# Three product slots in PSUM, with one shared bank for the next chunk's transposes, hidden sums and gates, and a new preparation schedule

A Trainium2 kernel in raw Bass, reviewed for correctness before it was run.

## The reference

~~~python
import numpy as np
import jax
import jax.numpy as jnp
def _softmax(x, axis=-1):
    return jax.nn.softmax(x, axis=axis)
def _gelu(x):
    return jax.nn.gelu(x, approximate=True)
def _silu(x):
    return jax.nn.silu(x)
def _sigmoid(x):
    return jax.nn.sigmoid(x)
def _layernorm(x, axis=-1, eps=1e-05):
    m = jnp.mean(x, axis=axis, keepdims=True)
    v = jnp.var(x, axis=axis, keepdims=True)
    return (x - m) / jnp.sqrt(v + eps)
def _scatter_add(tgt, idx, src, axis=0):
    return tgt.at[idx].add(src)
def _segment_sum(src, seg, n):
    return jax.ops.segment_sum(src, seg, n)
kernel_name = 'mk_rec_standalone_d1_rec_r8_a882db'
def setup_inputs(seed: int=0):
    np.random.seed(seed)
    _w = jnp.asarray
    def _rec_inputs():
        import jax
        import jax.numpy as jnp
        _rk = jax.random.key(seed)
        r_x = jax.random.randint(jax.random.fold_in(_rk, 1), (2048, 24), 0, 1000, jnp.int32)
        return r_x
    r_x = _rec_inputs()
    def _L0_rec_setup():
        import jax, jax.numpy as jnp
        import numpy as np
        B, F, E, VOCAB = (1024, 24, 32, 1000)
        RED = max(1, F // 8)
        I_IDX, J_IDX = np.triu_indices(F, k=1)
        P = len(I_IDX)
        OFFSETS = np.concatenate([[0], np.cumsum([VOCAB] * F)[:-1]]).astype(np.int64)
        D_IN = F * (F - 1) * E
        MLP1, MLP2 = (64, 32)
        BN_EPS = 1e-05
        def _bilinear(t, bl_W, bl_b):
            vi = t[:, I_IDX, :]
            vj = t[:, J_IDX, :]
            p = (jnp.einsum('bpe,pef->bpf', vi, bl_W) + bl_b) * vj
            return p.reshape(t.shape[0], -1)
        def _bn_relu(h, g, b):
            mu = h.mean(axis=0)
            var = ((h - mu) ** 2).mean(axis=0)
            return jax.nn.relu((h - mu) * jax.lax.rsqrt(var + BN_EPS) * g + b)
        key = jax.random.key(seed)
        ks = jax.random.split(key, 16)
        s = lambda *sh: 1.0 / np.sqrt(sh[-1])
        return {'x': jax.random.randint(ks[0], (B, F), 0, VOCAB, dtype=jnp.int64), 'emb': jax.random.normal(ks[1], (F * VOCAB + 1, E), jnp.float32) * 0.05, 'se_w1': jax.random.normal(ks[2], (RED, F), jnp.float32) * s(RED, F), 'se_w2': jax.random.normal(ks[3], (F, RED), jnp.float32) * s(F, RED), 'bl_W': jax.random.normal(ks[4], (P, E, E), jnp.float32) * s(P, E, E), 'bl_b': jax.random.normal(ks[5], (P, E), jnp.float32) * 0.01, 'w1': jax.random.normal(ks[6], (D_IN, MLP1), jnp.float32) * s(D_IN, MLP1), 'b1': jnp.zeros((MLP1,), jnp.float32), 'g1': jnp.ones((MLP1,), jnp.float32), 'be1': jnp.zeros((MLP1,), jnp.float32), 'w2': jax.random.normal(ks[7], (MLP1, MLP2), jnp.float32) * s(MLP1, MLP2), 'b2': jnp.zeros((MLP2,), jnp.float32), 'g2': jnp.ones((MLP2,), jnp.float32), 'be2': jnp.zeros((MLP2,), jnp.float32), 'w3': jax.random.normal(ks[8], (MLP2, 1), jnp.float32) * s(MLP2, 1), 'b3': jnp.zeros((1,), jnp.float32)}
    _L0_rec_all = _L0_rec_setup()
    _L0_rec_in = {k: v for k, v in _L0_rec_all.items() if k in ('emb', 'se_w1', 'se_w2', 'bl_W', 'bl_b', 'w1', 'b1', 'g1', 'be1', 'w2', 'b2', 'g2', 'be2', 'w3', 'b3')}
    del _L0_rec_all
    return {'r_x': r_x, 'L0_rec_emb': _L0_rec_in['emb'], 'L0_rec_se_w1': _L0_rec_in['se_w1'], 'L0_rec_se_w2': _L0_rec_in['se_w2'], 'L0_rec_bl_W': _L0_rec_in['bl_W'], 'L0_rec_bl_b': _L0_rec_in['bl_b'], 'L0_rec_w1': _L0_rec_in['w1'], 'L0_rec_b1': _L0_rec_in['b1'], 'L0_rec_g1': _L0_rec_in['g1'], 'L0_rec_be1': _L0_rec_in['be1'], 'L0_rec_w2': _L0_rec_in['w2'], 'L0_rec_b2': _L0_rec_in['b2'], 'L0_rec_g2': _L0_rec_in['g2'], 'L0_rec_be2': _L0_rec_in['be2'], 'L0_rec_w3': _L0_rec_in['w3'], 'L0_rec_b3': _L0_rec_in['b3']}
def reference(r_x, L0_rec_emb, L0_rec_se_w1, L0_rec_se_w2, L0_rec_bl_W, L0_rec_bl_b, L0_rec_w1, L0_rec_b1, L0_rec_g1, L0_rec_be1, L0_rec_w2, L0_rec_b2, L0_rec_g2, L0_rec_be2, L0_rec_w3, L0_rec_b3):
    import jax
    import jax.numpy as jnp
    def _L0_rec_ref(x, emb, se_w1, se_w2, bl_W, bl_b, w1, b1, g1, be1, w2, b2, g2, be2, w3, b3):
        import jax, jax.numpy as jnp
        import numpy as np
        B, F, E, VOCAB = (1024, 24, 32, 1000)
        RED = max(1, F // 8)
        I_IDX, J_IDX = np.triu_indices(F, k=1)
        P = len(I_IDX)
        OFFSETS = np.concatenate([[0], np.cumsum([VOCAB] * F)[:-1]]).astype(np.int64)
        D_IN = F * (F - 1) * E
        MLP1, MLP2 = (64, 32)
        BN_EPS = 1e-05
        def _bilinear(t, bl_W, bl_b):
            vi = t[:, I_IDX, :]
            vj = t[:, J_IDX, :]
            p = (jnp.einsum('bpe,pef->bpf', vi, bl_W) + bl_b) * vj
            return p.reshape(t.shape[0], -1)
        def _bn_relu(h, g, b):
            mu = h.mean(axis=0)
            var = ((h - mu) ** 2).mean(axis=0)
            return jax.nn.relu((h - mu) * jax.lax.rsqrt(var + BN_EPS) * g + b)
        idx = x + jnp.asarray(OFFSETS)[None, :]
        e = emb[idx]
        z = e.mean(axis=2)
        a = jax.nn.relu(z @ se_w1.T)
        A = jax.nn.relu(a @ se_w2.T)
        v = e * A[:, :, None]
        concat_p = jnp.concatenate([_bilinear(e, bl_W, bl_b), _bilinear(v, bl_W, bl_b)], axis=1)
        h = _bn_relu(concat_p @ w1 + b1, g1, be1)
        h = _bn_relu(h @ w2 + b2, g2, be2)
        out = (h @ w3 + b3).squeeze(1)
        return jax.nn.sigmoid(out)
    y = _L0_rec_ref(r_x, L0_rec_emb, L0_rec_se_w1, L0_rec_se_w2, L0_rec_bl_W, L0_rec_bl_b, L0_rec_w1, L0_rec_b1, L0_rec_g1, L0_rec_be1, L0_rec_w2, L0_rec_b2, L0_rec_g2, L0_rec_be2, L0_rec_w3, L0_rec_b3)
    return y
_drawn_inputs = setup_inputs
def setup_inputs(seed=0):
    import zlib
    import numpy as np
    out = dict(_drawn_inputs(seed))
    spreads = {'L0_rec_b1': (0.0, 0.8),
     'L0_rec_g1': (1.0, 0.2),
     'L0_rec_be1': (0.0, 0.1),
     'L0_rec_b2': (0.0, 0.8),
     'L0_rec_g2': (1.0, 0.2),
     'L0_rec_be2': (0.0, 0.1)}
    factors = {'L0_rec_se_w1': 8.0, 'L0_rec_se_w2': 8.0}
    for name, (base, spread) in spreads.items():
        noise = np.random.default_rng([zlib.crc32(name.encode()), seed]).standard_normal(out[name].shape)
        drawn = base * np.exp(spread * noise) if base else spread * noise
        out[name] = jnp.asarray(drawn.astype(out[name].dtype))
    for name, factor in factors.items():
        out[name] = (out[name] * factor).astype(out[name].dtype)
    return out
~~~

## The kernel before

This version passed the check below.

~~~python
from contextlib import ExitStack
import concourse.bass as bass
from concourse import mybir
F32 = mybir.dt.float32
F32R = mybir.dt.float32r
I32 = mybir.dt.int32
ALU = mybir.AluOpType
ACT = mybir.ActivationFunctionType
PARTS = 128
FIELDS_PER_BLOCK = 4
STACK_SLOTS = 6
Q_SLOTS = 3
W_PIECES = 4
MLP_PIECES = 2
CB = 512
BN_EPS = 1e-5
def plan_groups(F):
    nb = F // FIELDS_PER_BLOCK
    first = [i * F - i * (i + 1) // 2 for i in range(F)]
    def pair(i, j):
        return first[i] + j - i - 1
    groups, placed, tiles = [], [], 0
    for I in range(nb):
        i0, i1, i2, i3 = range(4 * I, 4 * I + 4)
        for i in (i0, i1, i3, i2):
            for J in range(I + 1, nb):
                for q in range(4):
                    placed.append((pair(i, 4 * J + q), tiles, q, len(groups)))
                groups.append((J, [(i, tiles)], True))
                tiles += 1
        for q, j in ((1, i1), (2, i2), (3, i3)):
            placed.append((pair(i0, j), tiles, q, len(groups)))
        placed.append((pair(i1, i3), tiles + 1, 0, len(groups)))
        groups.append((I, [(i0, tiles), (i1, tiles + 1)], False))
        placed.append((pair(i1, i2), tiles + 2, 2, len(groups)))
        placed.append((pair(i2, i3), tiles + 3, 3, len(groups)))
        groups.append((I, [(i1, tiles + 2), (i2, tiles + 3)], False))
        tiles += 4
    return groups, placed, tiles
def lay_out(F, E, bl_W, bl_b, w1, se_w1, se_w2, b1, g1, be1, b2, g2, be2, w3, b3):
    import numpy as np
    groups, placed, tiles = plan_groups(F)
    M1, M2 = w1.shape[1], w3.shape[0]
    R = se_w1.shape[0]
    pair_weights = np.zeros((E, 4 * tiles, E), bl_W.dtype)
    mlp_weights = np.zeros((4, E, len(groups), 2, M1), w1.dtype)
    biases = np.zeros((4, E, len(groups)), bl_b.dtype)
    w1_of_pair = w1.reshape(2, -1, E, M1)
    for p, tile, q, g in placed:
        pair_weights[:, 4 * tile + q, :] = bl_W[p]
        mlp_weights[q, :, g, :, :] = w1_of_pair[:, p].transpose(1, 0, 2)
        biases[q, :, g] = bl_b[p]
    down = np.repeat(se_w1.T.reshape(-1, 4, R).transpose(1, 0, 2), E, axis=0)
    up = np.zeros((4, E, F * E), se_w2.dtype)
    up[:, 0:R, :] = np.repeat(se_w2.T, E, axis=1)
    vectors1 = np.zeros((PARTS, 3), b1.dtype)
    vectors1[0:M1] = np.stack([b1, g1, be1], axis=1)
    vectors2 = np.zeros((M2, 5), b2.dtype)
    vectors2[:, 0:4] = np.stack([b2, g2, be2, w3[:, 0]], axis=1)
    vectors2[0, 4] = b3[0]
    return {"pair_weights": pair_weights.reshape(E, -1), "mlp_weights": mlp_weights.reshape(PARTS, -1),
            "biases": biases.reshape(PARTS, -1), "down": down.reshape(PARTS, -1), "up": up.reshape(PARTS, -1),
            "vectors1": vectors1, "vectors2": vectors2}
def build(nc, x, emb, w2, pair_weights, mlp_weights, biases, down, up, vectors1, vectors2, out):
    B, F = x.shape
    rows, E = emb.shape
    vocab = (rows - 1) // F
    M1, M2 = w2.shape
    NB = F // FIELDS_PER_BLOCK
    R = down.shape[1] // NB
    NCH = B // CB
    TB = CB // PARTS
    assert E * FIELDS_PER_BLOCK == PARTS and M1 == 64 and B % CB == 0
    groups, _, NT = plan_groups(F)
    NG = len(groups)
    users = list(dict.fromkeys(i for _, parts, _ in groups for i, _ in parts))
    slot_of = {i: k % STACK_SLOTS for k, i in enumerate(users)}
    per_slot = [len(users[s::STACK_SLOTS]) for s in range(STACK_SLOTS)]
    last_of_field = {i: max(g for g, (_, parts, _) in enumerate(groups) if i in [a for a, _ in parts]) for i in users}
    last_full_of_block = {J: max([g for g, (b, _, f) in enumerate(groups) if b == J and f], default=None)
                          for J in range(NB)}
    last_of_block = {J: max(g for g, (b, _, _) in enumerate(groups) if b == J) for J in range(NB)}
    first_of_block = {I: min(g for g, (_, parts, _) in enumerate(groups) if parts[0][0] // 4 == I) for I in range(NB)}
    with ExitStack() as ctx:
        def sb(name, shape, dt=F32):
            return ctx.enter_context(nc.sbuf_tensor(name, shape, dt))
        def ps(name, shape, dt=F32):
            return ctx.enter_context(nc.psum_tensor(name, shape, dt))
        def sem(name):
            return ctx.enter_context(nc.semaphore(name))
        pairW = sb("pairW", [PARTS, NT * PARTS], F32R)
        mlpW = sb("mlpW", [PARTS, NG, 2, M1])
        pair_bias = sb("pair_bias", [PARTS, NG])
        gate_down = sb("gate_down", [PARTS, NB, R])
        gate_up = sb("gate_up", [PARTS, F * E], F32R)
        ident = sb("ident", [PARTS, PARTS])
        fold = sb("fold", [PARTS, M1])
        w2s = sb("w2s", [M1, M2])
        vec1 = sb("vec1", [PARTS, 3])
        vec2 = sb("vec2", [M2, 5])
        w3s, b3s = vec2[:, 3:4], vec2[0:1, 4:5]
        EV_COLS = 2 * NB * CB
        work = sb("work", [PARTS, EV_COLS + B + Q_SLOTS * 2 * CB])
        raw = work[:, 0:NT * PARTS]
        EV = work[:, 0:EV_COLS].rearrange("p (s j b) -> p s j b", s=2, j=NB)
        H = work[:, EV_COLS:EV_COLS + B]
        Q = work[:, EV_COLS + B:EV_COLS + B + Q_SLOTS * 2 * CB].rearrange("p (k s b) -> p k s b", k=Q_SLOTS, s=2)
        EVnext = sb("EVnext", [PARTS, 2, NB, CB])
        HL = sb("HL", [PARTS, 2, 2, 2, CB], F32R)
        stack = sb("stack", [PARTS, STACK_SLOTS, 2, CB], F32R)
        nat = sb("nat", [PARTS, TB, F * E])
        a_stack = sb("a_stack", [PARTS, CB], F32R)
        up_raw = EVnext[:, 1, :, :].rearrange("p j b -> p (j b)")[:, 0:F * E]
        xs = sb("xs", [PARTS, B // PARTS, F], I32)
        field_base = sb("field_base", [PARTS, TB, F], I32)
        idx = sb("idx", [PARTS, TB, F], I32)
        stats1 = sb("stats1", [M1, NCH, 6])
        stats2 = sb("stats2", [M2, NCH, 6])
        bn = sb("bn", [M1, 2, 8])
        act1 = nat[0:M1, :, :].rearrange("p t c -> p (t c)")[:, 0:B]
        lin2 = EVnext[0:M2].rearrange("p s j b -> p (s j b)")[:, 0:B]
        act2 = EVnext[0:M2].rearrange("p s j b -> p (s j b)")[:, B:2 * B]
        probs = EVnext[0:1].rearrange("p s j b -> p (s j b)")[:, 2 * B:3 * B]
        Y = [ps(f"Y{k}", [PARTS, 2, CB]) for k in range(2)]
        acc = ps("acc", [PARTS, CB])
        T = [ps(f"T{k}", [PARTS, CB]) for k in range(2)]
        gate = ps("gate", [PARTS, CB])
        names = ("x_in base_done idx_done idx_seen ident_clear ident_done fold_ready a_clear up_in hi_up up_ready "
                 "down_in hi_w pairW_ready mlpW_in bias_in vectors_in t_done en_ready z_done a_ready a_split b_done vn_ready "
                 "hi_ready lo_ready y_done q_done q_free acc_free folded stat1 norm1 sd1 act1_done lin2_done lin2_ready "
                 "stat2 norm2 sd2 act2_done out_lin prob_done stored").split()
        S = {n: sem(n) for n in names}
        (x_in, base_done, idx_done, idx_seen, ident_clear, ident_done, fold_ready, a_clear, up_in, hi_up, up_ready,
         down_in, hi_w, pairW_ready, mlpW_in, bias_in, vectors_in, t_done, en_ready, z_done, a_ready, a_split, b_done, vn_ready,
         hi_ready, lo_ready, y_done, q_done, q_free, acc_free, folded, stat1, norm1, sd1, act1_done, lin2_done,
         lin2_ready, stat2, norm2, sd2, act2_done, out_lin, prob_done, stored) = [S[n] for n in names]
        w_in = [sem(f"w_in{k}") for k in range(W_PIECES)]
        gathered = [sem(f"gathered{J}") for J in range(NB)]
        ev_in = [sem(f"ev_in{J}") for J in range(NB)]
        stack_in = [sem(f"stack_in{s}") for s in range(STACK_SLOTS)]
        def stack_landed(i, n):
            return (n * per_slot[slot_of[i]] + users.index(i) // STACK_SLOTS + 1) * 64
        W_COLS = NT * PARTS // W_PIECES
        xv = x.rearrange("(t p) f -> p t f", p=PARTS)
        block = ctx.enter_context(nc.Block())
        @block.sync
        def _(sp):
            sp.dma_start(xs[:], xv).then_inc(x_in, 16)
            sp.dma_start(up_raw, up).then_inc(up_in, 16)
            for k in range(W_PIECES):
                for q in range(4):
                    sp.dma_start(raw[q * E:(q + 1) * E, k * W_COLS:(k + 1) * W_COLS],
                                 pair_weights[:, k * W_COLS:(k + 1) * W_COLS]).then_inc(w_in[k], 16)
            sp.dma_start(gate_down[:].rearrange("p j r -> p (j r)"), down).then_inc(down_in, 16)
            sp.dma_start(pair_bias[:], biases).then_inc(bias_in, 16)
            mlpW_rows = mlpW[:].rearrange("p g a m -> p (g a m)")
            for k in range(MLP_PIECES):
                cols = slice(k * NG * 2 * M1 // MLP_PIECES, (k + 1) * NG * 2 * M1 // MLP_PIECES)
                sp.dma_start(mlpW_rows[:, cols], mlp_weights[:, cols]).then_inc(mlpW_in, 16)
            sp.dma_start(vec1[:], vectors1).then_inc(vectors_in, 16)
            sp.dma_start(vec2[:], vectors2).then_inc(vectors_in, 16)
            sp.dma_start(w2s[:], w2).then_inc(vectors_in, 16)
            def value(v):
                return v if isinstance(v, int) else sp.to_reg(v)
            def swap(J, n):
                landed = value(n * 32 + 16)
                split = value(n * (2 * NB) + 2 * J + 2)
                read = value(n * NG + (last_full_of_block[J] or 0) + 1)
                sp.wait_ge(ev_in[J], landed)
                if J >= 1:
                    sp.wait_ge(lo_ready, split)
                if last_full_of_block[J] is not None:
                    sp.wait_ge(q_done, read)
                sp.dma_start(EV[0:E, :, J, :], EV[3 * E:4 * E, :, J, :]).then_inc(ev_in[J], 16)
            def feed(n, is_first):
                def take(J):
                    made = value(n * NB + J + 1)
                    read = value((n - 1) * NG + last_of_block[J] + 1)
                    sp.wait_ge(vn_ready, made)
                    if not is_first:
                        sp.wait_ge(q_done, read)
                    sp.dma_start(EV[:, :, J, :], EVnext[:, :, J, :]).then_inc(ev_in[J], 16)
                def build_stack(i):
                    I, r, slot = i // 4, i % 4, slot_of[i]
                    split = value(n * (2 * NB) + 2 * I + 2)
                    sharing = users[slot::STACK_SLOTS]
                    k = sharing.index(i)
                    if k:
                        through = value(n * NG + last_of_field[sharing[k - 1]] + 1)
                    elif not is_first:
                        through = value((n - 1) * NG + last_of_field[sharing[-1]] + 1)
                    sp.wait_ge(lo_ready, split)
                    if k or not is_first:
                        sp.wait_ge(y_done, through)
                    for q in range(4):
                        sp.dma_start(stack[q * E:(q + 1) * E, slot, :, :].bitcast(F32),
                                     HL[r * E:(r + 1) * E, I % 2, :, q % 2, :].bitcast(F32)).then_inc(stack_in[slot], 16)
                if is_first:
                    sp.wait_ge(pairW_ready, W_PIECES)
                take(1)
                build_stack(users[0])
                for J in range(2, NB):
                    take(J)
                build_stack(users[1])
                take(0)
                swap(0, n)
                for k, i in enumerate(users[2:]):
                    if k % 4 == 0 and i > 4:
                        swap(i // 4, n)
                    build_stack(i)
            feed(0, True)
            with sp.Fori(1, NCH) as n:
                feed(n, False)
            sp.wait_ge(prob_done, NCH)
            sp.dma_start(out.rearrange("(o b) -> o b", o=1), probs).then_inc(stored, 16)
            sp.wait_ge(stored, 16)
        @block.gpsimd
        def _(pool):
            nc.gpsimd.iota(field_base[:], pattern=[[0, TB], [vocab, F]], base=0, channel_multiplier=0
                           ).then_inc(base_done, 1)
            pool.wait_ge(ident_clear, 1)
            nc.gpsimd.affine_select(out=ident[:], in_=ident[:], compare_op=ALU.not_equal, fill=1.0, base=0,
                                    pattern=[[-1, PARTS]], channel_multiplier=1).then_inc(ident_done, 1)
            pool.wait_ge(base_done, 1)
            pool.wait_ge(x_in, 16)
            def gather(n, is_first):
                if not is_first:
                    for J in range(NB):
                        pool.wait_ge(gathered[J], n * (16 * FIELDS_PER_BLOCK * TB))
                    pool.wait_ge(t_done, n * NB)
                nc.gpsimd.tensor_tensor(idx[:], xs[:, bass.ds(n * TB, TB), :], field_base[:], ALU.add
                                        ).then_inc(idx_done, 1)
                pool.wait_ge(idx_done, n + 1)
                pool.sem_inc(idx_seen, 1)
                for J in range(NB):
                    for t in range(TB):
                        for f in range(FIELDS_PER_BLOCK * J, FIELDS_PER_BLOCK * (J + 1)):
                            nc.gpsimd.indirect_dma_start(
                                nat[:, t, f * E:(f + 1) * E], None, emb,
                                bass.IndirectOffsetOnAxis(ap=idx[:, t, f:f + 1], axis=0)).then_inc(gathered[J], 16)
            gather(0, True)
            with pool.Fori(1, NCH) as n:
                gather(n, False)
        PREP_T = 47
        PREP_Z = 49
        PREP_B = 55
        PREP_S = 67
        SPLIT_AT = {3: 1, 20: 2, 38: 3, 47: 4, 63: 5}
        @block.tensor
        def _(pe):
            def transpose_block(J, n, is_first):
                pe.wait_ge(gathered[J], (n + 1) * (16 * FIELDS_PER_BLOCK * TB))
                if J >= 2:
                    pe.wait_ge(en_ready, n * NB + J - 1)
                elif not is_first:
                    pe.wait_ge(vn_ready, n * NB + J - 1)
                for t in range(TB):
                    mm = nc.tensor.transpose(T[J % 2][:, t * PARTS:(t + 1) * PARTS],
                                             nat[:, t, J * PARTS:(J + 1) * PARTS], ident[:])
                mm.then_inc(t_done, 1)
            def gate_hidden(J, n, is_first):
                pe.wait_ge(en_ready, n * NB + J + 1)
                if J == 0 and not is_first:
                    pe.wait_ge(a_ready, n)
                mm = nc.tensor.matmul(gate[0:R, :], gate_down[:, J, :], EVnext[:, 0, J, :],
                                      start=(J == 0), stop=(J == NB - 1))
                if J == NB - 1:
                    mm.then_inc(z_done, 1)
            def gate_block(J, n):
                if J == 0:
                    pe.wait_ge(a_split, 2 * n + 2)
                if J >= 2:
                    pe.wait_ge(vn_ready, n * NB + J - 1)
                nc.tensor.matmul(T[J % 2][:], gate_up[:, J * PARTS:(J + 1) * PARTS], a_stack[:],
                                 start=True, stop=True).then_inc(b_done, 1)
            def products(g, n, is_first=False):
                _, parts, _ = groups[g]
                for i, _ in parts:
                    pe.wait_ge(stack_in[slot_of[i]], stack_landed(i, n))
                if not is_first:
                    pe.wait_ge(q_done, n * NG + g - 1)
                for s in range(2):
                    for k, (i, tile) in enumerate(parts):
                        mm = nc.tensor.matmul(Y[g % 2][:, s, :], pairW[:, tile * PARTS:(tile + 1) * PARTS],
                                              stack[:, slot_of[i], s, :],
                                              start=(k == 0), stop=(k == len(parts) - 1))
                mm.then_inc(y_done, 1)
            def contract(g, n):
                pe.wait_ge(q_done, n * NG + g + 1)
                if g == 0:
                    pe.wait_ge(acc_free, n + 1)
                for s in range(2):
                    mm = nc.tensor.matmul(acc[s * M1:(s + 1) * M1, :], mlpW[:, g, s, :], Q[:, g % Q_SLOTS, s, :],
                                          start=(g == 0), stop=(g == NG - 1))
                mm.then_inc(q_free, 1)
            def chunk(n, prepare):
                for g in range(NG):
                    if g + 2 < NG:
                        products(g + 2, n)
                    elif prepare:
                        products(g + 2 - NG, n + 1)
                    contract(g, n)
                    if prepare:
                        if PREP_T <= g < PREP_T + NB:
                            transpose_block(g - PREP_T, n + 1, False)
                        if PREP_Z <= g < PREP_Z + NB:
                            gate_hidden(g - PREP_Z, n + 1, False)
                        if PREP_B <= g < PREP_B + NB:
                            gate_block(g - PREP_B, n + 1)
            pe.sem_inc(q_free, Q_SLOTS)
            pe.sem_inc(acc_free, 1)
            pe.wait_ge(ident_done, 1)
            pe.wait_ge(down_in, 16)
            for J in range(NB):
                transpose_block(J, 0, True)
                if J:
                    gate_hidden(J - 1, 0, True)
            gate_hidden(NB - 1, 0, True)
            pe.wait_ge(up_ready, 2)
            for J in range(NB):
                gate_block(J, 0)
            pe.wait_ge(pairW_ready, W_PIECES)
            pe.wait_ge(mlpW_in, 16 * MLP_PIECES)
            products(0, 0, True)
            products(1, 0, True)
            with pe.Fori(0, NCH - 1) as n:
                chunk(n, True)
            chunk(NCH - 1, False)
            banks = [Y[n // 2][:, n % 2, :] for n in range(NCH)]
            pe.wait_ge(acc_free, NCH + 1)
            pe.wait_ge(fold_ready, 2)
            pe.wait_ge(vectors_in, 16 * 3)
            for n in range(NCH):
                nc.tensor.matmul(banks[n][0:M1, :], fold[:], H[:, n * CB:(n + 1) * CB],
                                 start=True, stop=True).then_inc(folded, 1)
            for n in range(NCH):
                pe.wait_ge(act1_done, n + 1)
                nc.tensor.matmul(banks[n][0:M2, :], w2s[:], act1[:, n * CB:(n + 1) * CB],
                                 start=True, stop=True).then_inc(lin2_done, 1)
            for n in range(NCH):
                pe.wait_ge(act2_done, n + 1)
                nc.tensor.matmul(banks[n][0:1, :], w3s, act2[:, n * CB:(n + 1) * CB],
                                 start=True, stop=True).then_inc(out_lin, 1)
        @block.scalar
        def _(act):
            act.wait_ge(up_in, 16)
            nc.scalar.copy(gate_up[:], up_raw).then_inc(hi_up, 1)
            for k in range(W_PIECES):
                act.wait_ge(w_in[k], 16 * 4)
                nc.scalar.copy(pairW[:, k * W_COLS:(k + 1) * W_COLS], raw[:, k * W_COLS:(k + 1) * W_COLS]
                               ).then_inc(hi_w, 1)
            def en(J, n, is_first):
                act.wait_ge(t_done, n * NB + J + 1)
                if not is_first:
                    act.wait_ge(ev_in[J], n * 32 - 16)
                    if J == 0:
                        act.wait_ge(lo_ready, (n - 1) * (2 * NB) + 2)
                nc.scalar.copy(EVnext[:, 0, J, :], T[J % 2][:]).then_inc(en_ready, 1)
            def hidden(n, is_first):
                act.wait_ge(z_done, n + 1)
                if is_first:
                    act.wait_ge(pairW_ready, W_PIECES)
                    act.wait_ge(a_clear, 1)
                else:
                    act.wait_ge(b_done, n * NB)
                for q in range(2):
                    nc.scalar.activation(a_stack[q * E:q * E + R, :], gate[0:R, :], ACT.Relu, scale=1.0 / E)
                nc.scalar.activation(H[0:R, bass.ds(n * CB, CB)], gate[0:R, :], ACT.Relu, scale=1.0 / E
                                     ).then_inc(a_ready, 1)
            def high(J, n):
                if J == 1:
                    act.wait_ge(y_done, n * NG + 1)
                elif J >= 2:
                    for i in users:
                        if i // 4 == J - 2:
                            act.wait_ge(stack_in[slot_of[i]], stack_landed(i, n))
                if J == 0:
                    act.wait_ge(en_ready, n * NB + J + 1)
                    nc.scalar.copy(HL[:, J % 2, 0, 0, :], EVnext[:, 0, J, :]).then_inc(hi_ready, 1)
                    act.wait_ge(vn_ready, n * NB + J + 1)
                    nc.scalar.copy(HL[:, J % 2, 1, 0, :], EVnext[:, 1, J, :]).then_inc(hi_ready, 1)
                else:
                    act.wait_ge(ev_in[J], n * 32 + 16)
                    for s in range(2):
                        nc.scalar.copy(HL[:, J % 2, s, 0, :], EV[:, s, J, :]).then_inc(hi_ready, 1)
            def chunk(n, prepare):
                for g in range(NG):
                    if g in SPLIT_AT:
                        high(SPLIT_AT[g], n)
                    if prepare:
                        if PREP_T <= g < PREP_T + NB:
                            en(g - PREP_T, n + 1, False)
                        if g == PREP_Z + NB:
                            hidden(n + 1, False)
                        if g == PREP_S:
                            for i in users:
                                if i // 4 == NB - 2:
                                    act.wait_ge(stack_in[slot_of[i]], stack_landed(i, n))
                            high(0, n + 1)
                act.wait_ge(q_free, n * NG + NG + Q_SLOTS)
                nc.scalar.activation(H[:, bass.ds(n * CB, CB)], acc[:], ACT.Identity, bias=vec1[:, 0:1]
                                     ).then_inc(acc_free, 1)
            for J in range(NB):
                en(J, 0, True)
            hidden(0, True)
            high(0, 0)
            act.wait_ge(vectors_in, 16 * 3)
            with act.Fori(0, NCH - 1) as n:
                chunk(n, True)
            chunk(NCH - 1, False)
            banks = [Y[n // 2][:, n % 2, :] for n in range(NCH)]
            for layer, (stat, sd, width) in enumerate(((stat1, sd1, M1), (stat2, sd2, M2))):
                act.wait_ge(stat, NCH + 2)
                nc.scalar.activation(bn[0:width, layer, 3:4], bn[0:width, layer, 2:3], ACT.Sqrt).then_inc(sd, 1)
                if layer == 0:
                    act.wait_ge(norm1, 4)
                    for n in range(NCH):
                        nc.scalar.activation(act1[:, n * CB:(n + 1) * CB], banks[n][0:M1, :], ACT.Relu,
                                             scale=bn[0:M1, 0, 5:6], bias=bn[0:M1, 0, 7:8]).then_inc(act1_done, 1)
                else:
                    act.wait_ge(norm2, 4)
                    for n in range(NCH):
                        nc.scalar.activation(act2[:, n * CB:(n + 1) * CB], lin2[:, n * CB:(n + 1) * CB], ACT.Relu,
                                             scale=bn[0:M2, 1, 5:6], bias=bn[0:M2, 1, 7:8]).then_inc(act2_done, 1)
            for n in range(NCH):
                act.wait_ge(out_lin, n + 1)
                nc.scalar.activation(probs[:, n * CB:(n + 1) * CB], banks[n][0:1, :], ACT.Sigmoid, bias=b3s
                                     ).then_inc(prob_done, 1)
        @block.vector
        def _(dve):
            nc.vector.memset(ident[:], 0.0).then_inc(ident_clear, 1)
            nc.vector.memset(a_stack[:].bitcast(F32), 0.0).then_inc(a_clear, 1)
            dve.wait_ge(ident_done, 1)
            for a in range(2):
                nc.vector.tensor_copy(fold[a * M1:(a + 1) * M1, :], ident[a * M1:(a + 1) * M1, a * M1:(a + 1) * M1]
                                      ).then_inc(fold_ready, 1)
            dve.wait_ge(hi_up, 1)
            for q in (1, 3):
                rows = gate_up[q * E:(q + 1) * E, :]
                nc.vector.tensor_tensor(rows, up_raw[q * E:(q + 1) * E, :], rows.bitcast(F32), ALU.subtract
                                        ).then_inc(up_ready, 1)
            for k in range(W_PIECES):
                dve.wait_ge(hi_w, k + 1)
                cols = pairW[2 * E:4 * E, k * W_COLS:(k + 1) * W_COLS]
                nc.vector.tensor_tensor(cols, raw[2 * E:4 * E, k * W_COLS:(k + 1) * W_COLS], cols.bitcast(F32),
                                        ALU.subtract).then_inc(pairW_ready, 1)
            def split_hidden(n):
                dve.wait_ge(a_ready, n + 1)
                for q in (2, 3):
                    nc.vector.tensor_tensor(a_stack[q * E:q * E + R, :], H[0:R, bass.ds(n * CB, CB)],
                                            a_stack[0:R, :].bitcast(F32), ALU.subtract).then_inc(a_split, 1)
            def v(J, n):
                dve.wait_ge(b_done, n * NB + J + 1)
                nc.vector.scalar_tensor_tensor(out=EVnext[:, 1, J, :], in0=T[J % 2][:], scalar=0.0,
                                               in1=EVnext[:, 0, J, :], op0=ALU.max, op1=ALU.mult
                                               ).then_inc(vn_ready, 1)
            def low(J, n):
                whole = EVnext if J == 0 else EV
                for s in range(2):
                    dve.wait_ge(hi_ready, n * (2 * NB) + 2 * J + s + 1)
                    nc.vector.tensor_tensor(HL[:, J % 2, s, 1, :], whole[:, s, J, :],
                                            HL[:, J % 2, s, 0, :].bitcast(F32), ALU.subtract).then_inc(lo_ready, 1)
            def multiply(g, n):
                J, _, full = groups[g]
                if full and g == min(k for k, (b, _, f) in enumerate(groups) if b == J and f):
                    dve.wait_ge(ev_in[J], n * 32 + 16)
                elif not full and g == last_of_block[J] - 1:
                    dve.wait_ge(ev_in[J], n * 32 + 32)
                dve.wait_ge(y_done, n * NG + g + 1)
                dve.wait_ge(q_free, n * NG + g + 1)
                nc.vector.scalar_tensor_tensor(out=Q[:, g % Q_SLOTS, :, :], in0=Y[g % 2][:], scalar=pair_bias[:, g:g + 1],
                                               in1=EV[:, :, J, :], op0=ALU.add, op1=ALU.mult).then_inc(q_done, 1)
            def chunk(n, prepare):
                for g in range(NG):
                    if g in SPLIT_AT:
                        low(SPLIT_AT[g], n)
                    multiply(g, n)
                    if prepare:
                        if g == PREP_B - 1:
                            split_hidden(n + 1)
                        if PREP_B < g <= PREP_B + NB:
                            v(g - PREP_B - 1, n + 1)
                        if g == PREP_S:
                            low(0, n + 1)
            split_hidden(0)
            for J in range(NB):
                v(J, 0)
            low(0, 0)
            dve.wait_ge(bias_in, 16)
            with dve.Fori(0, NCH - 1) as n:
                chunk(n, True)
            chunk(NCH - 1, False)
            banks = [Y[n // 2][:, n % 2, :] for n in range(NCH)]
            dve.wait_ge(vectors_in, 16 * 3)
            for layer, (stat, sd, norm, stats, vec, width) in enumerate((
                    (stat1, sd1, norm1, stats1, vec1, M1), (stat2, sd2, norm2, stats2, vec2, M2))):
                for n in range(NCH):
                    if layer == 0:
                        dve.wait_ge(folded, n + 1)
                        nc.vector.bn_stats(stats[:, n, :], banks[n][0:M1, :]).then_inc(stat, 1)
                    else:
                        dve.wait_ge(lin2_done, n + 1)
                        nc.vector.tensor_scalar(lin2[:, n * CB:(n + 1) * CB], banks[n][0:M2, :], vec2[:, 0:1], None,
                                                ALU.add).then_inc(lin2_ready, 1)
                        dve.wait_ge(lin2_ready, n + 1)
                        nc.vector.bn_stats(stats[:, n, :], lin2[:, n * CB:(n + 1) * CB]).then_inc(stat, 1)
                col = [bn[0:width, layer, k:k + 1] for k in range(8)]
                dve.wait_ge(stat, NCH)
                nc.vector.bn_aggr(bn[0:width, layer, 0:2], stats[:].rearrange("p n k -> p (n k)")).then_inc(stat, 1)
                dve.wait_ge(stat, NCH + 1)
                nc.vector.tensor_scalar(col[2], col[1], BN_EPS, None, ALU.add).then_inc(stat, 1)
                dve.wait_ge(sd, 1)
                nc.vector.reciprocal(col[4], col[3]).then_inc(norm, 1)
                dve.wait_ge(norm, 1)
                nc.vector.tensor_tensor(col[5], col[4], vec[0:width, 1:2], ALU.mult).then_inc(norm, 1)
                dve.wait_ge(norm, 2)
                nc.vector.tensor_tensor(col[6], col[5], col[0], ALU.mult).then_inc(norm, 1)
                dve.wait_ge(norm, 3)
                nc.vector.tensor_tensor(col[7], vec[0:width, 2:3], col[6], ALU.subtract).then_inc(norm, 1)
_PLACED = ["pair_weights", "mlp_weights", "biases", "down", "up", "vectors1", "vectors2"]
def kernel(**inputs):
    import numpy as np
    import concourse.bacc as bacc
    from concourse.bass_utils import run_bass_kernel_spmd
    nc = bacc.Bacc("TRN2", target_bir_lowering=False, num_devices=1)
    given = {name.removeprefix("L0_rec_"): np.asarray(a) for name, a in inputs.items()}
    F, E = given["r_x"].shape[1], given["emb"].shape[1]
    placed = lay_out(F, E, *[given[n] for n in ("bl_W", "bl_b", "w1", "se_w1", "se_w2", "b1", "g1", "be1",
                                                "b2", "g2", "be2", "w3", "b3")])
    arrays, args = {}, []
    for name, a in [("x", given["r_x"]), ("emb", given["emb"]), ("w2", given["w2"])] + [(n, placed[n]) for n in _PLACED]:
        a = np.ascontiguousarray(a)
        arrays[f"in_{name}"] = a
        args.append(nc.dram_tensor(f"in_{name}", a.shape, mybir.dt.from_np(a.dtype), kind="ExternalInput").ap())
    out = nc.dram_tensor("out_prob", (arrays["in_x"].shape[0],), F32, kind="ExternalOutput").ap()
    build(nc, *args, out)
    r = run_bass_kernel_spmd(nc, [arrays], core_ids=[0])
    return r.results[0]["out_prob"]
~~~

## The change

The change gives the pair products a third PSUM slot, so that TensorE can run three groups ahead of VectorE's multiply. To pay for it, the two transpose banks and the separate gate bank become one bank `T`, which carries the next chunk's transposes, then its hidden sums, then its gates one at a time. The first chunk is prepared before any product runs, so its hidden sums and gates borrow the idle `Y` banks. The preparation steps are spread over new group numbers to suit the single bank.

~~~diff
--- before.py
+++ after.py
@@ -9,8 +9,9 @@
 PARTS = 128
 FIELDS_PER_BLOCK = 4
 STACK_SLOTS = 6
 Q_SLOTS = 3
+Y_SLOTS = 3
 W_PIECES = 4
 MLP_PIECES = 2
 CB = 512
 BN_EPS = 1e-5
@@ -120,12 +121,13 @@
         act1 = nat[0:M1, :, :].rearrange("p t c -> p (t c)")[:, 0:B]
         lin2 = EVnext[0:M2].rearrange("p s j b -> p (s j b)")[:, 0:B]
         act2 = EVnext[0:M2].rearrange("p s j b -> p (s j b)")[:, B:2 * B]
         probs = EVnext[0:1].rearrange("p s j b -> p (s j b)")[:, 2 * B:3 * B]
-        Y = [ps(f"Y{k}", [PARTS, 2, CB]) for k in range(2)]
+        Y = [ps(f"Y{k}", [PARTS, 2, CB]) for k in range(Y_SLOTS)]
         acc = ps("acc", [PARTS, CB])
-        T = [ps(f"T{k}", [PARTS, CB]) for k in range(2)]
-        gate = ps("gate", [PARTS, CB])
+        T = ps("T", [PARTS, CB])
+        first_hidden = Y[0][0:R, 0, :]
+        first_gates = [Y[J // 2][:, J % 2, :] for J in range(NB)]
         names = ("x_in base_done idx_done idx_seen ident_clear ident_done fold_ready a_clear up_in hi_up up_ready "
                  "down_in hi_w pairW_ready mlpW_in bias_in vectors_in t_done en_ready z_done a_ready a_split b_done vn_ready "
                  "hi_ready lo_ready y_done q_done q_free acc_free folded stat1 norm1 sd1 act1_done lin2_done lin2_ready "
                  "stat2 norm2 sd2 act2_done out_lin prob_done stored").split()
@@ -196,10 +198,14 @@
                         sp.dma_start(stack[q * E:(q + 1) * E, slot, :, :].bitcast(F32),
                                      HL[r * E:(r + 1) * E, I % 2, :, q % 2, :].bitcast(F32)).then_inc(stack_in[slot], 16)
                 if is_first:
                     sp.wait_ge(pairW_ready, W_PIECES)
-                take(1)
-                build_stack(users[0])
+                if is_first:
+                    build_stack(users[0])
+                    take(1)
+                else:
+                    take(1)
+                    build_stack(users[0])
                 for J in range(2, NB):
                     take(J)
                 build_stack(users[1])
                 take(0)
@@ -241,48 +247,48 @@
             gather(0, True)
             with pool.Fori(1, NCH) as n:
                 gather(n, False)
         PREP_T = 47
-        PREP_Z = 49
-        PREP_B = 55
+        PREP_Z = 48
+        PREP_A = 55
+        PREP_B = [58 + 2 * J for J in range(NB)]
+        PREP_V = [60 + 2 * J for J in range(NB)]
         PREP_S = 67
-        SPLIT_AT = {3: 1, 20: 2, 38: 3, 47: 4, 63: 5}
+        SPLIT_AT = {3: 1, 20: 2, 38: 3, 44: 4, 63: 5}
         @block.tensor
         def _(pe):
             def transpose_block(J, n, is_first):
                 pe.wait_ge(gathered[J], (n + 1) * (16 * FIELDS_PER_BLOCK * TB))
-                if J >= 2:
-                    pe.wait_ge(en_ready, n * NB + J - 1)
+                if J >= 1:
+                    pe.wait_ge(en_ready, n * NB + J)
                 elif not is_first:
-                    pe.wait_ge(vn_ready, n * NB + J - 1)
+                    pe.wait_ge(vn_ready, n * NB)
                 for t in range(TB):
-                    mm = nc.tensor.transpose(T[J % 2][:, t * PARTS:(t + 1) * PARTS],
+                    mm = nc.tensor.transpose(T[:, t * PARTS:(t + 1) * PARTS],
                                              nat[:, t, J * PARTS:(J + 1) * PARTS], ident[:])
                 mm.then_inc(t_done, 1)
             def gate_hidden(J, n, is_first):
-                pe.wait_ge(en_ready, n * NB + J + 1)
-                if J == 0 and not is_first:
-                    pe.wait_ge(a_ready, n)
-                mm = nc.tensor.matmul(gate[0:R, :], gate_down[:, J, :], EVnext[:, 0, J, :],
+                pe.wait_ge(en_ready, n * NB + (J + 1 if is_first else NB))
+                mm = nc.tensor.matmul(first_hidden if is_first else T[0:R, :], gate_down[:, J, :], EVnext[:, 0, J, :],
                                       start=(J == 0), stop=(J == NB - 1))
                 if J == NB - 1:
                     mm.then_inc(z_done, 1)
-            def gate_block(J, n):
+            def gate_block(J, n, is_first):
                 if J == 0:
                     pe.wait_ge(a_split, 2 * n + 2)
-                if J >= 2:
-                    pe.wait_ge(vn_ready, n * NB + J - 1)
-                nc.tensor.matmul(T[J % 2][:], gate_up[:, J * PARTS:(J + 1) * PARTS], a_stack[:],
+                elif not is_first:
+                    pe.wait_ge(vn_ready, n * NB + J)
+                nc.tensor.matmul(first_gates[J] if is_first else T[:], gate_up[:, J * PARTS:(J + 1) * PARTS], a_stack[:],
                                  start=True, stop=True).then_inc(b_done, 1)
             def products(g, n, is_first=False):
                 _, parts, _ = groups[g]
                 for i, _ in parts:
                     pe.wait_ge(stack_in[slot_of[i]], stack_landed(i, n))
                 if not is_first:
-                    pe.wait_ge(q_done, n * NG + g - 1)
+                    pe.wait_ge(q_done, n * NG + g - Y_SLOTS + 1)
                 for s in range(2):
                     for k, (i, tile) in enumerate(parts):
-                        mm = nc.tensor.matmul(Y[g % 2][:, s, :], pairW[:, tile * PARTS:(tile + 1) * PARTS],
+                        mm = nc.tensor.matmul(Y[g % Y_SLOTS][:, s, :], pairW[:, tile * PARTS:(tile + 1) * PARTS],
                                               stack[:, slot_of[i], s, :],
                                               start=(k == 0), stop=(k == len(parts) - 1))
                 mm.then_inc(y_done, 1)
             def contract(g, n):
@@ -294,20 +300,20 @@
                                           start=(g == 0), stop=(g == NG - 1))
                 mm.then_inc(q_free, 1)
             def chunk(n, prepare):
                 for g in range(NG):
-                    if g + 2 < NG:
-                        products(g + 2, n)
+                    if g + Y_SLOTS < NG:
+                        products(g + Y_SLOTS, n)
                     elif prepare:
-                        products(g + 2 - NG, n + 1)
+                        products(g + Y_SLOTS - NG, n + 1)
                     contract(g, n)
                     if prepare:
                         if PREP_T <= g < PREP_T + NB:
                             transpose_block(g - PREP_T, n + 1, False)
                         if PREP_Z <= g < PREP_Z + NB:
                             gate_hidden(g - PREP_Z, n + 1, False)
-                        if PREP_B <= g < PREP_B + NB:
-                            gate_block(g - PREP_B, n + 1)
+                        if g in PREP_B:
+                            gate_block(PREP_B.index(g), n + 1, False)
             pe.sem_inc(q_free, Q_SLOTS)
             pe.sem_inc(acc_free, 1)
             pe.wait_ge(ident_done, 1)
             pe.wait_ge(down_in, 16)
@@ -317,13 +323,14 @@
                     gate_hidden(J - 1, 0, True)
             gate_hidden(NB - 1, 0, True)
             pe.wait_ge(up_ready, 2)
             for J in range(NB):
-                gate_block(J, 0)
+                gate_block(J, 0, True)
             pe.wait_ge(pairW_ready, W_PIECES)
             pe.wait_ge(mlpW_in, 16 * MLP_PIECES)
-            products(0, 0, True)
-            products(1, 0, True)
+            pe.wait_ge(vn_ready, NB)
+            for g in range(Y_SLOTS):
+                products(g, 0, True)
             with pe.Fori(0, NCH - 1) as n:
                 chunk(n, True)
             chunk(NCH - 1, False)
             banks = [Y[n // 2][:, n % 2, :] for n in range(NCH)]
@@ -354,19 +361,20 @@
                 if not is_first:
                     act.wait_ge(ev_in[J], n * 32 - 16)
                     if J == 0:
                         act.wait_ge(lo_ready, (n - 1) * (2 * NB) + 2)
-                nc.scalar.copy(EVnext[:, 0, J, :], T[J % 2][:]).then_inc(en_ready, 1)
+                nc.scalar.copy(EVnext[:, 0, J, :], T[:]).then_inc(en_ready, 1)
             def hidden(n, is_first):
                 act.wait_ge(z_done, n + 1)
                 if is_first:
                     act.wait_ge(pairW_ready, W_PIECES)
                     act.wait_ge(a_clear, 1)
                 else:
                     act.wait_ge(b_done, n * NB)
+                hidden_sums = first_hidden if is_first else T[0:R, :]
                 for q in range(2):
-                    nc.scalar.activation(a_stack[q * E:q * E + R, :], gate[0:R, :], ACT.Relu, scale=1.0 / E)
-                nc.scalar.activation(H[0:R, bass.ds(n * CB, CB)], gate[0:R, :], ACT.Relu, scale=1.0 / E
+                    nc.scalar.activation(a_stack[q * E:q * E + R, :], hidden_sums, ACT.Relu, scale=1.0 / E)
+                nc.scalar.activation(H[0:R, bass.ds(n * CB, CB)], hidden_sums, ACT.Relu, scale=1.0 / E
                                      ).then_inc(a_ready, 1)
             def high(J, n):
                 if J == 1:
                     act.wait_ge(y_done, n * NG + 1)
@@ -448,11 +456,11 @@
                 dve.wait_ge(a_ready, n + 1)
                 for q in (2, 3):
                     nc.vector.tensor_tensor(a_stack[q * E:q * E + R, :], H[0:R, bass.ds(n * CB, CB)],
                                             a_stack[0:R, :].bitcast(F32), ALU.subtract).then_inc(a_split, 1)
-            def v(J, n):
+            def v(J, n, is_first):
                 dve.wait_ge(b_done, n * NB + J + 1)
-                nc.vector.scalar_tensor_tensor(out=EVnext[:, 1, J, :], in0=T[J % 2][:], scalar=0.0,
+                nc.vector.scalar_tensor_tensor(out=EVnext[:, 1, J, :], in0=first_gates[J] if is_first else T[:], scalar=0.0,
                                                in1=EVnext[:, 0, J, :], op0=ALU.max, op1=ALU.mult
                                                ).then_inc(vn_ready, 1)
             def low(J, n):
                 whole = EVnext if J == 0 else EV
@@ -467,26 +475,27 @@
                 elif not full and g == last_of_block[J] - 1:
                     dve.wait_ge(ev_in[J], n * 32 + 32)
                 dve.wait_ge(y_done, n * NG + g + 1)
                 dve.wait_ge(q_free, n * NG + g + 1)
-                nc.vector.scalar_tensor_tensor(out=Q[:, g % Q_SLOTS, :, :], in0=Y[g % 2][:], scalar=pair_bias[:, g:g + 1],
+                nc.vector.scalar_tensor_tensor(out=Q[:, g % Q_SLOTS, :, :], in0=Y[g % Y_SLOTS][:], scalar=pair_bias[:, g:g + 1],
                                                in1=EV[:, :, J, :], op0=ALU.add, op1=ALU.mult).then_inc(q_done, 1)
             def chunk(n, prepare):
                 for g in range(NG):
                     if g in SPLIT_AT:
                         low(SPLIT_AT[g], n)
                     multiply(g, n)
                     if prepare:
-                        if g == PREP_B - 1:
+                        if g == PREP_A:
                             split_hidden(n + 1)
-                        if PREP_B < g <= PREP_B + NB:
-                            v(g - PREP_B - 1, n + 1)
+                        if g in PREP_V:
+                            v(PREP_V.index(g), n + 1, False)
                         if g == PREP_S:
                             low(0, n + 1)
             split_hidden(0)
             for J in range(NB):
-                v(J, 0)
-            low(0, 0)
+                v(J, 0, True)
+                if J == 0:
+                    low(0, 0)
             dve.wait_ge(bias_in, 16)
             with dve.Fori(0, NCH - 1) as n:
                 chunk(n, True)
             chunk(NCH - 1, False)
~~~

## The check

The check is the build for the chip, then a run in the instruction-level simulator with its race detector on. The run must end, and the outputs must be finite and agree with the reference within bounds. The ways it can end:

A. it passes
B. a data race: two accesses to the same memory (SBUF, PSUM or DRAM) that nothing orders, a PSUM bank conflict among them
C. a semaphore race: a wait that different increments can meet, or an increment or clear that is not ordered with a wait and can change what the wait sees
D. deadlock or hang: instructions wait on each other for ever, whether the build finds the cycle, the simulator stops, or the run times out
E. NaN or inf turns up in an output or on the way
F. wrong values: finite, but they differ from the reference by more than the check allows
G. a read of memory that was never written or still holds another tile's data, or an access out of bounds
H. the build refuses the kernel: no space, an operand or instruction that the hardware rules do not allow, or a check of the builder such as low-precision accumulation
I. the chip stops the program with an error

## The review, before the run

**Sizes.** F=24, NB=6, NG=72, NT=84, CB=512, NCH=4, R=3. PSUM holds `Y` with 3×2 banks, `acc` with 1 and `T` with 1, which is exactly 8. 72 is divisible by 3, so `g % Y_SLOTS` carries over from one chunk to the next.

**Prologue, checked.**
- `transpose_block(J, 0, True)` waits `en_ready >= J`, so ACT has emptied `T` before it is rewritten.
- `first_hidden` shares a bank with `first_gates[0]`. `gate_block(0)` waits `a_split >= 2`, which follows `a_ready` and therefore ACT's reads.
- The six first gates sit in six separate banks. `pe.wait_ge(vn_ready, NB)` holds the products until DVE has read them all.
- `low(0, 0)` after `v(0)` needs `hi_ready` 1 and 2, and ACT's second copy needs only `vn_ready >= 1`. There is no cycle.
- The first feed's `build_stack(users[0])` waits `lo_ready >= 2`, which does not depend on `take(1)`.

**Product ring, checked.** `products(g)` waits `q_done >= n*NG + g - 2`, meaning multiply g-3 has finished with the slot. Multiply g waits `q_free >= n*NG + g + 1`; with 3 seeded, that means contract g-3. Both counts match the ring sizes.

**`SPLIT_AT` 47 to 44, checked.** `high(4)` needs the stacks of fields 8 to 11. The latest is field 10, which waits `y_done >= 40`. `swap(2)` ahead of it needs `q_done >= 35`. Both are reached before group 44.

**Gates in `T`, later trips, checked.** For J >= 1, `gate_block(J)` waits `vn_ready >= n*NB + J`. PE issues it at groups 58, 60, …, 68 and DVE runs `v` at 60, 62, …, 70. For example, PE at group 60 needs `v(0)`, and DVE reaches it after multiply 60, whose product is already issued. This part alone has no cycle.

**Hidden sums in `T`, the least trusted place.** Non-first `gate_hidden` accumulates in `T[0:R, :]`, so it must come after every transpose has been copied out. The wait says so: `pe.wait_ge(en_ready, n * NB + (J + 1 if is_first else NB))`. The issue order does not. PE calls `transpose_block(g - PREP_T, …)` at groups 47 to 52, and with `PREP_Z = 48` it calls `gate_hidden(g - PREP_Z, …)` at groups 48 to 53.

Trace of chunk 0 preparing chunk 1, starting from `t_done = en_ready = 6`:
- Group 47: `transpose_block(0, 1)` raises `t_done` to 7, and ACT's `en(0)` raises `en_ready` to 7.
- Group 48: `transpose_block(1, 1)` passes its wait for 7 and raises `t_done` to 8. `en(1)` can raise `en_ready` to 8.
- Still group 48: `gate_hidden(0, 1, False)` waits `en_ready >= 12`.

Only `en` increments `en_ready`. `en(2)` waits `t_done >= 9`, which comes from `transpose_block(2, 1)` at PE group 49, behind the blocked wait in the same stream. PE stops there for good, and ACT stops at `en(2)`.

DVE can still multiply groups 48 to 51, whose products were issued, and then starves on `y_done`. SP and Pool end on counts that no longer move. Hardware reordering gives no escape: the Trainium skill's TensorE page says only weight loads are pulled ahead, while matmuls keep program order.

All four chunk bodies are built from this code, but the stop comes in the first trip of `pe.Fori(0, NCH - 1)`. Lowering the wait to J+1 would not help, because the remaining transposes would overwrite the partial sum in the shared bank. The calls themselves must come after group 52.

**Earlier failures.** Every reuse before that point is ordered by a quoted semaphore. Shapes and dtypes follow the old code, and no never-written region is read. Numerics are unchanged.

Chances: A 1%, B 2%, C 1%, D 94%, E 0%, F 1%, G 0%, H 1%, I 0%.

Forecast: D.

## The result

The version deadlocked.

~~~text
DeadlockException: Deadlock detected!
simulate(): machine quiescent with 9 timeline(s) still parked — deadlock:
  core 0 I-1722: parked on DeviceAcquire { device: Engine { engine: PE, component: WAIT_STAGE }, role: OTHER, parts: DeviceParts { mask: 65535, mode: 0 } }
  core 0 I-1722: parked on SemWait { wait: SyncWait { sync_type: semaphore, id: 118, ant_name: Some("en_ready"), wait_mode: sem_ge_reg, wait_value: None, wait_reg: Some("PE_tmp_1719") }, receive_overhead_ns: 29 }
  core 0 I-1724: parked on DeviceAcquire { device: Engine { engine: PE, component: WAIT_STAGE }, role: OTHER, parts: DeviceParts { mask: 65535, mode: 0 } }
  core 0 I-184: parked on SemWait { wait: SyncWait { sync_type: semaphore, id: 126, ant_name: Some("y_done"), wait_mode: sem_ge_imm, wait_value: Some(53), wait_reg: None }, receive_overhead_ns: 0 }
  core 0 I-2709: parked on SemWait { wait: SyncWait { sync_type: semaphore, id: 117, ant_name: Some("t_done"), wait_mode: sem_ge_reg, wait_value: None, wait_reg: Some("Activation_tmp_2706") }, receive_overhead_ns: 4 }
  core 0 I-3194: parked on SemWait { wait: SyncWait { sync_type: semaphore, id: 126, ant_name: Some("y_done"), wait_mode: sem_ge_reg, wait_value: None, wait_reg: Some("DVE_tmp_3191") }, receive_overhead_ns: 11 }
  core 0 I-3680: parked on SemWait { wait: SyncWait { sync_type: semaphore, id: 117, ant_name: Some("t_done"), wait_mode: sem_ge_reg, wait_value: None, wait_reg: Some("Pool_tmp_837") }, receive_overhead_ns: 8 }
  Core 0: PE waits for ACT, ACT waits for PE.
  The program has branches, so an instruction said to be still to come may never run.
  Core 0: PE is stuck at I-1722 (Matmult, kernel.py:271): en_ready (Sem118) is 8 and must be >= 12. ACT I-2700 (TensorCopy, kernel.py:365) adds 1 on each pass of its loop, and ACT is stuck in that loop at I-2709; 5 more instructions would add to it.
  Core 0: ACT is stuck at I-2709 (EventSemaphore, just before kernel.py:365): t_done (Sem117) is 8 and must be >= 9. PE I-1701 (Matmult, kernel.py:266) adds 1 on each pass of its loop, and PE is stuck in that loop at I-1722; 5 more instructions would add to it.
  Core 0: SP is stuck at I-184 (DMACopy, kernel.py:198): y_done (Sem126) is 52 and must be >= 53. PE I-1234 (Matmult, kernel.py:290) adds 1 on each pass of its loop, and PE is stuck in that loop at I-1722; 140 more instructions would add to it.
[cut]
~~~

## Why

**The fault.** Transposes and hidden sums share bank `T` in later chunks (as do the gates), and PE issues them in an order that the hidden sums' wait forbids. The offsets and the wait below close the cycle; the target is why the wait asks for all six copies:
- `PREP_Z = 48`, with `PREP_T = 47` unchanged;
- `pe.wait_ge(en_ready, n * NB + (J + 1 if is_first else NB))` in `gate_hidden`;
- the accumulation target `T[0:R, :]`.

The wait is the right one for a shared bank: no hidden sum may enter `T` until ACT has copied out all six transposes. The schedule still interleaves the two. Transposes are called at groups 47 to 52 and hidden sums at groups 48 to 53.

The old version could interleave them. Its sums had their own bank, `gate`, and its wait asked only for `J + 1` copies.

**Code order.** On PE, the first loop trip (n=0, preparing chunk 1) runs:
- group 47: `transpose_block(0, 1)`;
- group 48: `transpose_block(1, 1)`, then `gate_hidden(0, 1, False)`;
- group 49: `transpose_block(2, 1)`.

On ACT, `en(2)` waits for `t_done` before its copy, and that copy is the next increment of `en_ready`.

**Order of events.** The prologue leaves `t_done` and `en_ready` at 6. Groups 47 and 48 bring both to 8. `gate_hidden(0)` then needs 1·6 + 6 = 12, which is the message "en_ready (Sem118) is 8 and must be >= 12".

ACT at `en(2)` needs 1·6 + 2 + 1 = 9: "t_done (Sem117) is 8 and must be >= 9". The ninth increment belongs to `transpose_block(2, 1)`, which stands behind PE's blocked instruction. So PE waits for ACT's later copies, and ACT waits for PE's later transpose.

**The other parked engines follow from this.**
- PE had issued products 0 to 51, so `y_done` is 52. SP needs 53 to reuse the stack slot of field 8, last read by group 52, for field 15.
- DVE starves on `y_done` at multiply 52.
- Pool has passed `t_done >= 6` for its first loop trip and needs 12 in the second.

**Repair.** None is shown. A one-line change that follows from the code is `PREP_T = 43` (not run). Transposes and copies then sit at groups 43 to 48, and within a group `transpose_block` is called before `gate_hidden`. At group 48 all six transposes are issued before the wait for 12. ACT's `high(4)` at group 44, ahead of `en(1)`, needs nothing later than product 39 and multiply 36. Hidden sums stay at 48 to 53, ahead of ACT's `hidden` at 54 and DVE's `split_hidden` at 55. This removes the cycle itself and keeps the wait that protects `T`.

Two nearby edits would not do (neither run):
- `PREP_Z = 52` alone puts the last hidden sum at PE group 57. DVE would stop after multiply 55 waiting for `a_ready`, while PE at group 56 needs `q_done` 57: another cycle.
- Lowering the wait to `J + 1` lets hidden sums write `T` while transposes are still to pass through it.

**Unrelated lines.** The third `Y` slot, the first-chunk use of `Y` banks, `SPLIT_AT`, the reordered first `take` and the gate schedule play no part in this cycle.

**Not settled.** The run stopped here, so it does not show that the gate steps in `T`, the values or the later trips are sound.

## On a chip

It would hang on a chip too: the wait needs four more increments, and the transposes that lead to them come later in PE's own program. This rests on the code and on the Trainium skill's TensorE page, which says matmuls start and finish in program order and only weight loads are pulled ahead; no chip run is shown.

## The review in hindsight

The forecast was right. The deciding step was to set the issue order beside the wait: "The wait says so" followed by "The issue order does not", then the count from 6 to 8 against 12. The simulator printed the 8 and the 12, and the prediction that ACT stops at `en(2)` wanting 9 also held.

Three statements were loose. "All four chunk bodies are built from this code" is wrong, because `chunk(NCH - 1, False)` prepares nothing; of the four chunks, only the three loop trips contain these calls. "DVE can still multiply groups 48 to 51" includes group 48, but `contract(48)` already needed that multiply before PE reached the blocked wait.

"The calls themselves must come after group 52" is too strict, since group 52 itself would do on PE and the transposes could move earlier instead. It also leaves out that delaying `PREP_Z` on its own collides with `PREP_A = 55`.

## What to carry to other kernels

When two buffers are merged into one and a wait is strengthened to protect it, list the increments that the new count needs and find where each is issued. If any comes after the wait in the same engine's program, directly or through another engine that waits on it, the program stops. In an unrolled schedule driven by group offsets, print the order of calls per engine and check every wait against it. Do the same for a repair, since moving one offset can close another cycle further on.
